# A change to a kernel

A Trainium2 kernel in Tile. Each change is traced through the code before it is run; then its result is given, and at the end why.

## The inputs

From the reference program:

~~~python
kernel_name = 'mk_decoder_preln_d2_seqx_r8_1c85c8'
~~~

The reference program's inputs, by name, type and shape:

~~~text
x: float32 [16, 128, 256]
ctx_2048: float32 [16, 128, 256]
mask_1xSxS2_ff0: float32 [1, 128, 128]
L0_attn_W_Q: float32 [16, 256, 128]
L0_attn_W_K: float32 [16, 256, 128]
L0_attn_W_V: float32 [16, 256, 128]
L0_attn_W_O: float32 [16, 128, 256]
L0_attn_b_Q: float32 [16, 128]
L0_attn_b_K: float32 [16, 128]
L0_attn_b_V: float32 [16, 128]
L0_attn_b_O: float32 [256]
L0_xattn_time_decay: float32 [256]
L0_xattn_time_first: float32 [256]
L0_ffn_router_w: float32 [16, 256]
L0_ffn_w_gate: float32 [16, 256, 176]
L0_ffn_w_up: float32 [16, 256, 176]
L0_ffn_w_down: float32 [16, 176, 256]
L0_ffn_sh_gate: float32 [256, 704]
L0_ffn_sh_up: float32 [256, 704]
L0_ffn_sh_down: float32 [704, 256]
L0_ffn_sh_gate_w: float32 [256, 1]
L1_attn_g_q: float32 [256]
L1_attn_Wq: float32 [256, 256]
L1_attn_bq: float32 [256]
L1_attn_g_kv: float32 [256]
L1_attn_Wkv: float32 [256, 512]
L1_attn_bkv: float32 [512]
L1_attn_g_head: float32 [16]
L1_attn_Wo: float32 [256, 256]
L1_attn_bo: float32 [256]
L1_xattn_Wq: float32 [256, 2048]
L1_xattn_bq: float32 [2048]
L1_xattn_Wk: float32 [256, 512]
L1_xattn_bk: float32 [512]
L1_xattn_Wv: float32 [256, 512]
L1_xattn_bv: float32 [512]
L1_xattn_Wo: float32 [2048, 256]
L1_xattn_qn_w: float32 [128]
L1_xattn_kn_w: float32 [128]
L1_ffn_w_gate: float32 [832, 256]
L1_ffn_w_up: float32 [832, 256]
L1_ffn_w_down: float32 [256, 832]
~~~

## The kernel

This version passes the check below. Parts that the changes do not touch are left out, as marked.

~~~python
import math
from contextlib import ExitStack
import concourse.bass as bass
import concourse.tile as tile
from concourse import mybir
from concourse.masks import make_identity
from concourse._compat import with_exitstack
F32 = mybir.dt.float32
BF16 = mybir.dt.bfloat16
AF = mybir.ActivationFunctionType
ALU = mybir.AluOpType
AX = mybir.AxisListType
PSUM = bass.MemoryType.PSUM
P = 128
B = 16
S = 128
D = 256
NK = D // P
G = 4
NG = B // G
GT = G * S
H = 16
DH = 128
HD1 = 16
NKV = 4
E = 16
TOPK = 4
IMOE = 176
NE = E * IMOE
NEJ = NE // P
ISH = 704
SHJ = (ISH + P - 1) // P
IFF = 832
FFJ = (IFF + P - 1) // P
LN_EPS = 1e-5
ATT_EPS = 1.1920928955078125e-07
RMS_EPS = 1e-6
Q_EPS = 1e-5
IGNORE = -100000.0
NEG = -1e38
MAGIC = 12582912.0
RSQ = 1.0 / math.sqrt(DH)
@with_exitstack
def decoder(ctx, tc, a, out):
    nc = tc.nc
    V, A, PE, GP = nc.vector, nc.scalar, nc.tensor, nc.gpsimd
    const = ctx.enter_context(tc.tile_pool(name="const", bufs=1))
    wpool = ctx.enter_context(tc.tile_pool(name="weights", bufs=1))
    accp = ctx.enter_context(tc.tile_pool(name="acc", bufs=1, space=PSUM))
    psp = ctx.enter_context(tc.tile_pool(name="ps", bufs=6, space=PSUM))
    def ps4(name):
        return psp.tile([P, 4, P], F32, tag="ps", name=name)
    def ps1(name):
        return psp.tile([P, 512], F32, tag="ps", name=name)
    def accumulator(name):
        return accp.tile([P, NK, GT], F32, tag="acc", name=name)
    xt = []
# ... lines 58 to 72 left out
    bQ = vector_load("L0_attn_b_Q", [P, H])
    bK = vector_load("L0_attn_b_K", [P, H])
    bV = vector_load("L0_attn_b_V", [P, H])
    bO = vector_load("L0_attn_b_O", [P, NK])
    wo = wpool.tile([P, H, D], F32, tag="w4", name="wo")
    nc.sync.dma_start(wo, a["L0_attn_W_O"].rearrange("h e d -> e h d"))
    ident = const.tile([P, P], F32, name="ident")
# ... lines 80 to 82 left out
    ones = const.tile([P, P], F32, name="ones")
# ... lines 84 to 96 left out
    bq1 = broadcast_load("L1_attn_bq", D)
    bkv1 = broadcast_load("L1_attn_bkv", 2 * D)
    bo1 = broadcast_load("L1_attn_bo", D)
    bqx = vector_load("L1_xattn_bq", [P, H])
    bvx = vector_load("L1_xattn_bv", [P, NKV])
    bkx = broadcast_load("L1_xattn_bk", NKV * DH)
    qnw = vector_load("L1_xattn_qn_w", [P, 1])
    knw = vector_load("L1_xattn_kn_w", [P, 1])
    mask = const.tile([P, S], F32, name="mask")
    nc.scalar.dma_start(mask, a["mask_1xSxS2_ff0"][0])
    wq1 = const.tile([P, NK, D], F32, name="wq1")
    wkv1 = const.tile([P, NK, 2 * D], F32, name="wkv1")
    wo1 = const.tile([P, NK, D], F32, name="wo1")
    for w, name in ((wq1, "L1_attn_Wq"), (wkv1, "L1_attn_Wkv"), (wo1, "L1_attn_Wo")):
        nc.scalar.dma_start(w, a[name].rearrange("(k p) n -> p k n", p=P))
    def rsqrt(pool, src, shape, eps_, tag, scale=1.0):
        r = pool.tile(list(shape), F32, tag=tag, name=tag)
        A.activation(r, src, AF.Sqrt, bias=eps[eps_], scale=scale)
        V.reciprocal(r, r)
        return r
    def norm_stats(pool, g):
        st = pool.tile([P, G, 6], F32, tag="bnst", name="bnst")
        mv = pool.tile([P, G, 2], F32, tag="bnmv", name="bnmv")
        for t in range(G):
            V.bn_stats(st[:, t, :], xt[g * G + t])
            V.bn_aggr(mv[:, t, :], st[:, t, :])
        return mv, rsqrt(pool, mv[:, :, 1], [P, G], LN_EPS, "rstd")
    def norm_rows(pool, g, t, mv, scale):
        h = pool.tile([P, D], F32, tag="hrow", name="hrow", bufs=2)
        V.tensor_scalar(h, xt[g * G + t], mv[:, t, 0:1], scale[:, t : t + 1], ALU.subtract, ALU.mult)
        return h
    def norm_T(pool, g, mv, scale, dst):
        pts = [ps4("lnT") for _ in range(NK)]
        for t in range(G):
            h = norm_rows(pool, g, t, mv, scale)
            for k in range(NK):
                PE.transpose(pts[k][:, t, :], h[:, k * P : (k + 1) * P], ident)
        for k in range(NK):
            nc.any.tensor_copy(dst(k), pts[k])
    def layernorm_T(pool, g, bufs=2):
        hT = pool.tile([P, NK, GT], F32, tag="hT", name="hT", bufs=bufs)
        mv, rstd = norm_stats(pool, g)
        norm_T(pool, g, mv, rstd, lambda k: hT[:, k, :].rearrange("p (t s) -> p t s", t=G))
        return hT
    def add_back(g, yT, gate=None):
        for t in range(G):
            pb = ps1("addb")
            for k in range(NK):
                PE.transpose(pb[:, k * P : (k + 1) * P], yT[:, k, t * S : (t + 1) * S], ident)
            x = xt[g * G + t]
            if gate is None:
                V.tensor_tensor(x, x, pb[:, :D], ALU.add)
            else:
# ... lines 150 to 225 stand in the diff
        for k in range(NK):
            nc.sync.dma_start(
                w[:, k, :].rearrange("p (e i) -> p e i", e=E),
                a[name][:, k * P : (k + 1) * P, :].rearrange("e p i -> p e i"),
            )
    wd = wpool.tile([P, NEJ, D], F32, tag="w3", name="wd")
    nc.sync.dma_start(wd, a["L0_ffn_w_down"].rearrange("e i d -> (e i) d").rearrange("(j p) d -> p j d", p=P))
    wsh = wpool.tile([P, 2 * NK * ISH + SHJ * D], F32, tag="w4", name="wsh")
    wsg = wsh[:, : NK * ISH].rearrange("p (k i) -> p k i", k=NK)
    wsu = wsh[:, NK * ISH : 2 * NK * ISH].rearrange("p (k i) -> p k i", k=NK)
    wsd = wsh[:, 2 * NK * ISH :].rearrange("p (j d) -> p j d", d=D)
    nc.sync.dma_start(wsg, a["L0_ffn_sh_gate"].rearrange("(k p) i -> p k i", p=P))
    nc.sync.dma_start(wsu, a["L0_ffn_sh_up"].rearrange("(k p) i -> p k i", p=P))
# ... lines 239 to 244 left out
    with tc.tile_pool(name="wkv", bufs=2, reuse_waits="tile") as wkp:
# ... lines 246 to 256 left out
        for g in range(NG):
            mv, rstd = norm_stats(wkp, g)
            kp = [wkp.tile([P, G, SP], F32, tag=f"kp{k}", name=f"kp{k}") for k in range(NK)]
            norm_T(wkp, g, mv, rstd, lambda k: kp[k][:, :, 1:])
            yT = wkp.tile([P, NK, GT], F32, tag="yT", name="yT")
            for k in range(NK):
# ... lines 263 to 286 left out
                aa, aa0, _ = padded("aa", None)
                V.tensor_tensor_scan(flat(aa), flat(e1b), flat(ev), 0.0, ALU.mult, ALU.add)
                bb, bb0, _ = padded("bb", None)
# ... lines 290 to 311 left out
    with tc.tile_pool(name="moe", bufs=2, reuse_waits="tile") as mp:
        sel = mp.tile([E, NE], F32, name="sel", bufs=1)
        GP.memset(sel, 1.0)
        GP.affine_select(
            out=sel, in_=sel, pattern=[[1, NE]], compare_op=ALU.is_ge, fill=0.0,
            base=0, channel_multiplier=-IMOE,
        )
        GP.affine_select(
            out=sel, in_=sel, pattern=[[-1, NE]], compare_op=ALU.is_ge, fill=0.0,
            base=IMOE - 1, channel_multiplier=IMOE,
        )
        notfirst = mp.tile([P, G, E], F32, name="notfirst", bufs=1)
        V.memset(notfirst, 1.0)
# ... lines 325 to 331 stand in the diff
                for k in range(NK):
                    PE.matmul(
                        plg[:, t, : E + 1], hT[:, k, t * S : (t + 1) * S], rw[:, k, :],
                        start=k == 0, stop=k == NK - 1,
                    )
            lg = small("lg", [P, G, E + 1])
            V.tensor_copy(lg, plg[:, :, : E + 1])
            nmax = small("rmax", [P, G])
            V.tensor_reduce(nmax, lg[:, :, :E], AX.X, ALU.max, negate=True)
            pr = small("pr", [P, G, E])
            V.tensor_tensor(pr, lg[:, :, :E], last_dim(nmax, E), ALU.add)
            A.activation(pr, pr, AF.Exp)
            rs = small("rrs", [P, G])
# ... lines 345 to 347 left out
            sg = small("sg", [P, G])
# ... lines 349 to 361 left out
            V.tensor_tensor_scan(
                rank.rearrange("p t e -> p (t e)"), notfirst.rearrange("p t e -> p (t e)"),
                eq.rearrange("p t e -> p (t e)"), 0.0, ALU.mult, ALU.add,
            )
            V.tensor_tensor(rank, rank, last_dim(left, E), ALU.is_le)
            V.tensor_tensor(eq, eq, rank, ALU.mult)
            V.tensor_tensor(gt, gt, eq, ALU.add)
            comb = small("comb", [P, G, E])
            V.tensor_tensor(comb, pr, gt, ALU.mult)
            tot = small("tot", [P, G])
            V.tensor_reduce(tot, comb, AX.X, ALU.add)
# ... lines 373 to 412 stand in the diff
    nc.sync.dma_start(wkvx[:, 0], a["L1_xattn_Wk"].rearrange("(k p) n -> p k n", p=P))
    nc.sync.dma_start(wkvx[:, 1], a["L1_xattn_Wv"].rearrange("(k p) n -> p k n", p=P))
    wox = wpool.tile([P, H, D], F32, tag="w3", name="wox")
    nc.sync.dma_start(wox, a["L1_xattn_Wo"].rearrange("(h p) n -> p h n", p=P))
    wff = wpool.tile([P, 2, NK, IFF], F32, tag="w4", name="wff")
    nc.sync.dma_start(wff[:, 0], a["L1_ffn_w_gateT"].rearrange("(k p) n -> p k n", p=P))
    nc.sync.dma_start(wff[:, 1], a["L1_ffn_w_upT"].rearrange("(k p) n -> p k n", p=P))
    with tc.tile_pool(name="l1", bufs=2, reuse_waits="tile") as wk1:
        for k in range(NK):
            V.tensor_scalar_mul(wq1[:, k, :], wq1[:, k, :], gq1[:, k : k + 1])
            V.tensor_scalar_mul(wkv1[:, k, :], wkv1[:, k, :], gkv1[:, k : k + 1])
        gh = wk1.tile([P, 1], F32, name="gh", bufs=1)
        V.memset(gh, 0.0)
        for i in range(4):
            nc.sync.dma_start(gh[32 * i : 32 * i + HD1, :], a["L1_attn_g_head"])
        V.tensor_tensor(gh, gh, gh, ALU.mult)
        V.tensor_scalar_mul(gh, gh, 1.0 / math.sqrt(HD1))
        spread = []
        for i in range(2):
# ... lines 432 to 584 stand in the diff
        nc.sync.dma_start(wdr[:, : FFJ - 1, :], a["L1_ffn_w_downT"][: (FFJ - 1) * P, :].rearrange("(j p) d -> p j d", p=P))
        GP.memset(wdr[:, FFJ - 1, :], 0.0)
        nc.sync.dma_start(wdr[:nlast, FFJ - 1, :], a["L1_ffn_w_downT"][(FFJ - 1) * P :, :])
        def flat2(v):
            return v.rearrange("p k n -> p (k n)")
# ... lines 590 to 596 stand in the diff
            pm = ps1("wsum")
            PE.matmul(pm[:, 0:1], ones, part, start=True, stop=True)
            mean = fp.tile([P, 1], F32, tag=f"{tag}m", name=f"{tag}m", bufs=1)
            V.tensor_scalar(mean, pm[:, 0:1], 1.0 / (IFF * D), Q_EPS, ALU.mult, ALU.max)
            inv = fp.tile([P, 1], F32, tag=f"{tag}i", name=f"{tag}i", bufs=1)
            V.reciprocal(inv, mean)
            w = fp.tile(list(shape), BF16, tag=tag, name=tag, bufs=1)
            tmp = fp.tile([P, FFJ * D], F32, tag="wtmp", name="wtmp", bufs=1)
            n = src.shape[1]
            to_ints(flat2(w), src, inv, -1.0, 1.0, tmp[:, :n])
            return w, mean
        wgq, mg = quantised(flat2(wff[:, 0]), [P, NK, IFF], "wgq")
        wuq, mu = quantised(flat2(wff[:, 1]), [P, NK, IFF], "wuq")
        wdq, md = quantised(flat2(wdr), [P, FFJ, D], "wdq")
        def act_quant(src, n, tag):
            step = fp.tile([P, 1], F32, tag=f"{tag}st", name=f"{tag}st")
            V.tensor_reduce(step, src, AX.X, ALU.max, apply_absolute_value=True)
            V.tensor_scalar_max(step, step, Q_EPS)
            sc = fp.tile([P, 1], F32, tag=f"{tag}sc", name=f"{tag}sc")
            V.reciprocal(sc, step)
            V.tensor_scalar_mul(sc, sc, 127.0)
            V.tensor_scalar_mul(step, step, 1.0 / 127.0)
            tmp = fp.tile([P, n], F32, tag=f"{tag}tmp", name=f"{tag}tmp")
            q = fp.tile([P, n], BF16, tag=f"{tag}q", name=f"{tag}q")
            to_ints(q, src, sc, -128.0, 127.0, tmp)
            return q, step
        def transposed(q, n, tag):
            nj = (n + P - 1) // P
            pq = psp.tile([P, nj, P], BF16, tag="ps", name=f"{tag}pT")
            qT = fp.tile([P, nj, P], BF16, tag=f"{tag}T", name=f"{tag}T")
            for j in range(nj):
                m = min(P, n - j * P)
                PE.transpose(pq[:m, j, :], q[:, j * P : j * P + m], ident_b)
            full = n // P
            nc.any.tensor_copy(qT[:, :full, :], pq[:, :full, :])
            if full < nj:
                m = n - full * P
# ... lines 634 to 671 stand in the diff
        return np.ascontiguousarray(v.reshape(n, P).T)
    r = {k: np.asarray(v) for k, v in i.items()}
    r["ctxT"] = r.pop("ctx_2048").reshape(B * S, D).T
    for k in ("L0_attn_b_Q", "L0_attn_b_K", "L0_attn_b_V", "L1_xattn_bq"):
        r[k] = columns(r[k], H)
    for k in ("L0_attn_b_O", "L0_xattn_time_decay", "L0_xattn_time_first", "L1_attn_g_q", "L1_attn_g_kv"):
        r[k] = columns(r[k], NK)
    r["L1_xattn_bv"] = columns(r["L1_xattn_bv"], NKV)
    for k in ("L1_xattn_qn_w", "L1_xattn_kn_w", "L1_attn_g_head"):
        r[k] = r[k].reshape(-1, 1)
    r["L0_ffn_router"] = np.concatenate([r.pop("L0_ffn_router_w").T, r.pop("L0_ffn_sh_gate_w")], axis=1)
    for k in ("gate", "up", "down"):
# ... lines 684 to 699 left out
~~~

## The check

Each version is built for the chip and then run in the instruction-level simulator with its race detector on. The run must end, and the outputs must be finite and agree with the reference within bounds. A version can fail by a data race, a semaphore race, a deadlock, NaN or inf, wrong values, a read of memory that it has not written, or a refusal by the build. The simulator fills memory that was never written with NaN and refuses most reads of bytes that still belong to an earlier tile. Tile gives a tile its slot at its first write; tiles of one tag take their slots in the order in which the code first writes them, while other ready work may be reordered; a deadlock over slots is found when the kernel is built.

## Change 1, to the kernel above

~~~diff
--- before.py
+++ after.py
@@ -150,76 +150,111 @@
                 V.scalar_tensor_tensor(x, pb[:, :D], gate[:, t : t + 1], x, ALU.mult, ALU.add)
     def last_dim(v, n):
         return v.unsqueeze(len(v.shape)).to_broadcast(list(v.shape) + [n])
-    def softmax_T(pool, sc, scale_rows=True):
+    def softmax(pool, sc, bufs):
         nmax = pool.tile([P, 4], F32, tag="nmax", name="nmax", bufs=3)
         V.tensor_reduce(nmax, sc, AX.X, ALU.max, negate=True)
-        p = pool.tile([P, 4, S], F32, tag="prob", name="prob", bufs=2)
-        rs = pool.tile([P, 4], F32, tag="rsum", name="rsum", bufs=3)
+        p = pool.tile([P, 4, S], F32, tag="prob", name="prob", bufs=bufs)
+        rs = pool.tile([P, 4], F32, tag="rsum", name="rsum", bufs=4)
         for i in range(4):
             A.activation(p[:, i, :], sc[:, i, :], AF.Exp, bias=nmax[:, i : i + 1], accum_out=rs[:, i : i + 1])
-        if scale_rows:
-            V.reciprocal(rs, rs)
-            V.tensor_tensor(p, p, last_dim(rs, S), ALU.mult)
+        return p, rs
+    def normalised(p, rs):
+        V.reciprocal(rs, rs)
+        V.tensor_tensor(p, p, last_dim(rs, S), ALU.mult)
+    def heads_T(pool, p):
         pt = ps4("pT")
         for i in range(4):
             PE.transpose(pt[:, i, :], p[:, i, :], ident)
-        pT = pool.tile([P, 4, S], F32, tag="probT", name="probT", bufs=2)
+        pT = pool.tile([P, 4, S], F32, tag="probT", name="probT")
         nc.any.tensor_copy(pT, pt)
-        return pT, rs
+        return pT
+    def pipeline(n, stages):
+        for step in range(n + max(lag for _, lag in stages)):
+            for f, lag in stages:
+                if 0 <= step - lag < n:
+                    f(step - lag)
+    NQ = H // 4
+    def place(u):
+        return u // (NQ * G), u // G % NQ, u % G
     with tc.tile_pool(name="l0", bufs=2, reuse_waits="tile") as wk0:
-        for g in range(NG):
-            hT = layernorm_T(wk0, g)
-            acc = accumulator("acc_l0")
-            for hq in range(H // 4):
-                qT, kT = [], []
-                for i in range(4):
-                    h = 4 * hq + i
-                    for w, bias, dst, tag in ((wq, bQ, qT, "qT"), (wk, bK, kT, "kT")):
-                        pj = ps1("proj")
-                        for k in range(NK):
-                            PE.matmul(pj, w[:, k, h, :], hT[:, k, :], start=k == 0, stop=k == NK - 1)
-                        r = wk0.tile([P, GT], F32, tag=tag, name=tag, bufs=6)
-                        A.activation(r, pj, AF.Identity, bias=bias[:, h : h + 1])
-                        dst.append(r)
-                zT = wk0.tile([P, 4, GT], F32, tag="zT", name="zT")
-                for t in range(G):
-                    at = slice(t * S, (t + 1) * S)
-                    pv = ps1("projv")
-                    for k in range(NK):
-                        PE.matmul(
-                            pv,
-                            hT[:, k, at],
-                            wv[:, k, 4 * hq : 4 * hq + 4, :].rearrange("p h e -> p (h e)"),
-                            start=k == 0,
-                            stop=k == NK - 1,
-                        )
-                    v = wk0.tile([P, 4, DH], F32, tag="v", name="v", bufs=3)
-                    V.tensor_copy(v.rearrange("p h e -> p (h e)"), pv)
-                    psc = ps4("sc")
-                    for i in range(4):
-                        PE.matmul(psc[:, i, :], qT[i][:, at], kT[i][:, at], start=True, stop=True)
-                    sc = wk0.tile([P, 4, S], F32, tag="sc", name="sc")
-                    A.activation(sc, psc, AF.Copy, scale=RSQ)
-                    GP.affine_select(
-                        out=sc, in_=sc, pattern=[[0, 4], [-1, S]], compare_op=ALU.is_ge,
-                        fill=IGNORE, base=0, channel_multiplier=1,
-                    )
-                    pT, _ = softmax_T(wk0, sc)
-                    pz = ps4("z")
-                    for i in range(4):
-                        PE.matmul(pz[:, i, :], v[:, i, :], pT[:, i, :], start=True, stop=True)
-                    V.tensor_tensor(zT[:, :, at], pz, last_dim(bV[:, 4 * hq : 4 * hq + 4], S), ALU.add)
-                for i in range(4):
-                    h = 4 * hq + i
-                    for k in range(NK):
-                        PE.matmul(
-                            acc[:, k, :], wo[:, h, k * P : (k + 1) * P], zT[:, i, :],
-                            start=h == 0, stop=h == H - 1,
-                        )
-            yT = wk0.tile([P, NK, GT], F32, tag="yT", name="yT", bufs=1)
+        hTs, qTs, kTs, zTs, live, accs, yTs = {}, {}, {}, {}, {}, {}, {}
+        def project(g, hq, i):
+            h = 4 * hq + i
+            for w, bias, dst, tag in ((wq, bQ, qTs, "qT"), (wk, bK, kTs, "kT")):
+                pj = ps1("proj")
+                for k in range(NK):
+                    PE.matmul(pj, w[:, k, h, :], hTs[g][:, k, :], start=k == 0, stop=k == NK - 1)
+                r = wk0.tile([P, GT], F32, tag=tag, name=tag, bufs=8)
+                A.activation(r, pj, AF.Identity, bias=bias[:, h : h + 1])
+                dst[g, hq, i] = r
+        def scores(u):
+            g, hq, t = place(u)
+            at = slice(t * S, (t + 1) * S)
+            psc = ps4("sc")
+            for i in range(4):
+                PE.matmul(psc[:, i, :], qTs[g, hq, i][:, at], kTs[g, hq, i][:, at], start=True, stop=True)
+            sc = wk0.tile([P, 4, S], F32, tag="sc", name="sc")
+            A.activation(sc, psc, AF.Copy, scale=RSQ)
+            GP.affine_select(
+                out=sc, in_=sc, pattern=[[0, 4], [-1, S]], compare_op=ALU.is_ge,
+                fill=IGNORE, base=0, channel_multiplier=1,
+            )
+            pv = ps1("projv")
             for k in range(NK):
-                A.activation(yT[:, k, :], acc[:, k, :], AF.Identity, bias=bO[:, k : k + 1])
-            add_back(g, yT)
+                PE.matmul(
+                    pv, hTs[g][:, k, at], wv[:, k, 4 * hq : 4 * hq + 4, :].rearrange("p h e -> p (h e)"),
+                    start=k == 0, stop=k == NK - 1,
+                )
+            v = wk0.tile([P, 4, DH], F32, tag="v", name="v", bufs=3)
+            V.tensor_copy(v.rearrange("p h e -> p (h e)"), pv)
+            p, rs = softmax(wk0, sc, 2)
+            normalised(p, rs)
+            live[u] = p, v
+        def ahead(u):
+            g, hq, t = place(u)
+            if hq == NQ - 2 and t == 0 and g + 1 < NG:
+                hTs[g + 1] = layernorm_T(wk0, g + 1)
+            if (u // G + 1) < NG * NQ:
+                project(*place(u + G)[:2], t)
+        def turn(u):
+            p, v = live[u]
+            live[u] = heads_T(wk0, p), v
+        def values(u):
+            g, hq, t = place(u)
+            if t == 0:
+                zTs[g, hq] = wk0.tile([P, 4, GT], F32, tag="zT", name="zT")
+            pT, v = live.pop(u)
+            pz = ps4("z")
+            for i in range(4):
+                PE.matmul(pz[:, i, :], v[:, i, :], pT[:, i, :], start=True, stop=True)
+            V.tensor_tensor(
+                zTs[g, hq][:, :, t * S : (t + 1) * S], pz, last_dim(bV[:, 4 * hq : 4 * hq + 4], S), ALU.add
+            )
+        def project_out(u):
+            g, hq, i = place(u)
+            h = 4 * hq + i
+            if h == 0:
+                accs[g] = accumulator("acc_l0")
+            for k in range(NK):
+                PE.matmul(
+                    accs[g][:, k, :], wo[:, h, k * P : (k + 1) * P], zTs[g, hq][:, i, :],
+                    start=h == 0, stop=h == H - 1,
+                )
+            if h == H - 1:
+                yTs[g] = wk0.tile([P, NK, GT], F32, tag="yT", name="yT", bufs=1)
+                for k in range(NK):
+                    A.activation(yTs[g][:, k, :], accs[g][:, k, :], AF.Identity, bias=bO[:, k : k + 1])
+        def finish(u):
+            g, hq, i = place(u)
+            if hq == NQ - 1 and i == 3:
+                add_back(g, yTs[g])
+        hTs[0] = layernorm_T(wk0, 0)
+        for i in range(4):
+            project(0, 0, i)
+        pipeline(
+            NG * NQ * G,
+            [(scores, 0), (values, 2), (ahead, 0), (project_out, G + 2), (finish, G + 3), (turn, 1)],
+        )
     wg = wpool.tile([P, NK, NE], F32, tag="w1", name="wg")
     wu = wpool.tile([P, NK, NE], F32, tag="w2", name="wu")
     for w, name in ((wg, "L0_ffn_w_gate"), (wu, "L0_ffn_w_up")):
@@ -325,7 +360,8 @@
         V.memset(notfirst[:, :, 0:1], 0.0)
         def small(tag, shape):
             return mp.tile(list(shape), F32, tag=tag, name=tag)
-        for g in range(NG):
+        groups = {}
+        def route(g):
             hT = layernorm_T(mp, g)
             plg = psp.tile([P, G, 32], F32, tag="ps", name="plg")
             for t in range(G):
@@ -373,40 +409,63 @@
             V.tensor_scalar_max(tot, tot, 1e-9)
             V.reciprocal(tot, tot)
             V.tensor_tensor(comb, comb, last_dim(tot, E), ALU.mult)
+            groups[g] = hT, sg, comb
+        def route_T(g):
+            hT, sg, comb = groups[g]
             pc = ps1("pcombT")
             for t in range(G):
                 PE.transpose(pc[:E, t * S : (t + 1) * S], comb[:, t, :], ident)
             combT = small("combT", [E, GT])
             V.tensor_copy(combT, pc[:E, :])
-            def hidden(wgate, wup, c0, n, routed):
-                pg, pu = ps1("pg"), ps1("pu")
-                for w, d in ((wgate, pg), (wup, pu)):
-                    for k in range(NK):
-                        PE.matmul(d[:n, :], w[:, k, c0 : c0 + n], hT[:, k, :], start=k == 0, stop=k == NK - 1)
-                s = mp.tile([P, GT], F32, tag="silu", name="silu", bufs=3)
-                A.activation(s[:n, :], pg[:n, :], AF.Silu)
-                act = mp.tile([P, GT], F32, tag="act", name="act", bufs=3)
-                V.tensor_tensor(act[:n, :], s[:n, :], pu[:n, :], ALU.mult)
-                if routed:
-                    pw = ps1("pw")
-                    PE.matmul(pw[:n, :], sel[:, c0 : c0 + n], combT, start=True, stop=True)
-                    V.tensor_tensor(act[:n, :], act[:n, :], pw[:n, :], ALU.mult)
-                return act
-            for gate, wgate, wup, wdown, total in ((sg, wsg, wsu, wsd, ISH), (None, wg, wu, wd, NE)):
-                acc = accumulator("acc_moe")
-                nj = (total + P - 1) // P
-                for j in range(nj):
-                    n = min(P, total - j * P)
-                    act = hidden(wgate, wup, j * P, n, gate is None)
-                    for k in range(NK):
-                        PE.matmul(
-                            acc[:, k, :], wdown[:n, j, k * P : (k + 1) * P], act[:n, :],
-                            start=j == 0, stop=j == nj - 1,
-                        )
+            groups[g] = hT, sg, combT
+        NU = SHJ + NEJ
+        acts, maccs = {}, {}
+        def unit(u):
+            g, c = divmod(u, NU)
+            routed = c >= SHJ
+            j = c - SHJ if routed else c
+            n = min(P, (NE if routed else ISH) - j * P)
+            return g, c, routed, j, n
+        def hidden(u):
+            g, c, routed, j, n = unit(u)
+            if c == SHJ:
+                route_T(g)
+            if c == NU // 2 and g + 1 < NG:
+                route(g + 1)
+            hT, _, combT = groups[g]
+            cols = slice(j * P, j * P + n)
+            pg, pu = ps1("pg"), ps1("pu")
+            for w, d in ((wg if routed else wsg, pg), (wu if routed else wsu, pu)):
+                for k in range(NK):
+                    PE.matmul(d[:n, :], w[:, k, cols], hT[:, k, :], start=k == 0, stop=k == NK - 1)
+            s = mp.tile([P, GT], F32, tag="silu", name="silu", bufs=3)
+            A.activation(s[:n, :], pg[:n, :], AF.Silu)
+            act = mp.tile([P, GT], F32, tag="act", name="act", bufs=3)
+            V.tensor_tensor(act[:n, :], s[:n, :], pu[:n, :], ALU.mult)
+            if routed:
+                pw = ps1("pw")
+                PE.matmul(pw[:n, :], sel[:, cols], combT, start=True, stop=True)
+                V.tensor_tensor(act[:n, :], act[:n, :], pw[:n, :], ALU.mult)
+            acts[u] = act
+        def down(u):
+            g, c, routed, j, n = unit(u)
+            if j == 0:
+                maccs[g, routed] = accumulator("acc_moe")
+            acc, act, w = maccs[g, routed], acts.pop(u), wd if routed else wsd
+            last = j == (NEJ if routed else SHJ) - 1
+            for k in range(NK):
+                PE.matmul(acc[:, k, :], w[:n, j, k * P : (k + 1) * P], act[:n, :], start=j == 0, stop=last)
+            if last:
                 yT = mp.tile([P, NK, GT], F32, tag="yT", name="yT")
                 for k in range(NK):
                     nc.any.tensor_copy(yT[:, k, :], acc[:, k, :])
-                add_back(g, yT, gate)
+                maccs[g, routed] = yT
+        def finish(u):
+            g, c, routed, j, n = unit(u)
+            if c in (SHJ - 1, NU - 1):
+                add_back(g, maccs[g, routed], None if routed else groups[g][1])
+        route(0)
+        pipeline(NG * NU, [(hidden, 0), (down, 1), (finish, 2)])
     wqx = wpool.tile([P, NK, H * DH], F32, tag="w1", name="wqx")
     nc.sync.dma_start(wqx, a["L1_xattn_Wq"].rearrange("(k p) n -> p k n", p=P))
     wkvx = wpool.tile([P, 2, NK, NKV * DH], F32, tag="w2", name="wkvx")
@@ -432,153 +491,239 @@
             r = wk1.tile([P, 2 * H, 32], F32, tag=f"spread{i}", name=f"spread{i}", bufs=1)
             GP.memset(r, 0.0)
             spread.append(r)
-        for g in range(NG):
+        stats, hTs, sums, qkvs, heads, live, outs = {}, {}, {}, {}, {}, {}, {}
+        def start_group(g):
             mv, rstd = norm_stats(wk1, g)
             ms = wk1.tile([P, G], F32, tag="ms", name="ms")
             V.tensor_tensor(ms, mv[:, :, 1], rstd, ALU.mult)
             V.tensor_tensor(ms, ms, rstd, ALU.mult)
             rr = rsqrt(wk1, ms, [P, G], ATT_EPS, "rr")
             V.tensor_tensor(rr, rr, rstd, ALU.mult)
-            hT = wk1.tile([P, NK, GT], F32, tag="hT", name="hT")
-            norm_T(wk1, g, mv, rr, lambda k: hT[:, k, :].rearrange("p (t s) -> p t s", t=G))
-            qkv = []
-            ss = wk1.tile([P, G, 2 * H], F32, tag="ss", name="ss")
-            for t in range(G):
-                pq, pkv = ps1("pq"), ps1("pkv")
-                for w, d, n in ((wq1, pq, D), (wkv1, pkv, 2 * D)):
-                    for k in range(NK):
-                        PE.matmul(d[:, :n], hT[:, k, t * S : (t + 1) * S], w[:, k, :], start=k == 0, stop=k == NK - 1)
-                r = wk1.tile([P, 3 * D], F32, tag="qkv", name="qkv", bufs=6)
-                V.tensor_tensor(r[:, :D], pq[:, :D], bq1, ALU.add)
-                V.tensor_tensor(r[:, D:], pkv, bkv1, ALU.add)
-                sq = wk1.tile([P, 2 * H, HD1], F32, tag="sq", name="sq")
-                A.activation(sq.rearrange("p h d -> p (h d)"), r[:, : 2 * D], AF.Square)
-                V.tensor_reduce(ss[:, t, :], sq, AX.X, ALU.add)
-                qkv.append(r)
-            rh = rsqrt(wk1, ss, [P, G, 2 * H], ATT_EPS, "rh", scale=1.0 / HD1)
-            for t in range(G):
-                sp = spread[t % 2]
-                r = qkv[t]
-                V.tensor_tensor(
-                    sp[:, :, :HD1], r[:, : 2 * D].rearrange("p (h d) -> p h d", d=HD1),
-                    last_dim(rh[:, t, :], HD1), ALU.mult,
+            stats[g] = mv, rr
+            sums[g] = wk1.tile([P, G, 2 * H], F32, tag="ss", name="ss")
+        def norm_group(g):
+            mv, rr = stats.pop(g)
+            hTs[g] = wk1.tile([P, NK, GT], F32, tag="hT", name="hT")
+            norm_T(wk1, g, mv, rr, lambda k: hTs[g][:, k, :].rearrange("p (t s) -> p t s", t=G))
+        def project(g, t):
+            pq, pkv = ps1("pq"), ps1("pkv")
+            for w, d, n in ((wq1, pq, D), (wkv1, pkv, 2 * D)):
+                for k in range(NK):
+                    PE.matmul(d[:, :n], hTs[g][:, k, t * S : (t + 1) * S], w[:, k, :], start=k == 0, stop=k == NK - 1)
+            r = wk1.tile([P, 3 * D], F32, tag="qkv", name="qkv", bufs=9)
+            V.tensor_tensor(r[:, :D], pq[:, :D], bq1, ALU.add)
+            V.tensor_tensor(r[:, D:], pkv, bkv1, ALU.add)
+            sq = wk1.tile([P, 2 * H, HD1], F32, tag="sq", name="sq")
+            A.activation(sq.rearrange("p h d -> p (h d)"), r[:, : 2 * D], AF.Square)
+            V.tensor_reduce(sums[g][:, t, :], sq, AX.X, ALU.add)
+            qkvs[g * G + t] = r
+        def head_norms(g):
+            sums[g] = rsqrt(wk1, sums[g], [P, G, 2 * H], ATT_EPS, "rh", scale=1.0 / HD1)
+        def split_heads(b):
+            sp = spread[b % 2]
+            V.tensor_tensor(
+                sp[:, :, :HD1], qkvs[b][:, : 2 * D].rearrange("p (h d) -> p h d", d=HD1),
+                last_dim(sums[b // G][:, b % G, :], HD1), ALU.mult,
+            )
+            pqT, pkT = ps4("pqT"), ps4("pkT")
+            for d, o in ((pqT, 0), (pkT, H)):
+                for c in range(4):
+                    PE.transpose(d[:, c, :], sp[:, o + 4 * c : o + 4 * c + 4, :].rearrange("p h d -> p (h d)"), ident)
+            qT = wk1.tile([P, 4, S], F32, tag="qT", name="qT")
+            V.tensor_scalar_mul(qT, pqT, gh)
+            kT = wk1.tile([P, 4, S], F32, tag="kT", name="kT")
+            A.copy(kT, pkT)
+            heads[b] = qT, kT
+        def ahead(u):
+            b, i = divmod(u, 4)
+            g, at = divmod(u, 4 * G)
+            if i == 1 and b + 1 < B:
+                split_heads(b + 1)
+            if g + 1 < NG:
+                if at == 0:
+                    start_group(g + 1)
+                elif at == 2:
+                    norm_group(g + 1)
+                elif at in (4, 6, 8, 10):
+                    project(g + 1, (at - 4) // 2)
+                elif at == 11:
+                    head_norms(g + 1)
+        def scores(u):
+            b, i = divmod(u, 4)
+            qT, kT = heads[b]
+            rows = slice(32 * i, 32 * i + HD1)
+            psc = ps4("sc")
+            for c in range(4):
+                PE.matmul(psc[:, c, :], qT[rows, c, :], kT[rows, c, :], start=True, stop=True)
+            live[u] = softmax(wk1, psc, 3)
+        def turn(u):
+            p, rs = live[u]
+            live[u] = heads_T(wk1, p), rs
+        def values(u):
+            b, i = divmod(u, 4)
+            if i == 0:
+                outs[b] = ps1("po"), wk1.tile([P, 4, 4], F32, tag="rsa", name="rsa")
+            po, rsa = outs[b]
+            pT, rs = live.pop(u)
+            V.tensor_copy(rsa[:, :, i], rs)
+            for c in range(4):
+                h = 4 * c + i
+                PE.matmul(
+                    po[:, h * HD1 : (h + 1) * HD1], pT[:, c, :],
+                    qkvs[b][:, 2 * D + h * HD1 : 2 * D + (h + 1) * HD1], start=True, stop=True,
                 )
-                pqT, pkT = ps4("pqT"), ps4("pkT")
-                for d, o in ((pqT, 0), (pkT, H)):
-                    for c in range(4):
-                        PE.transpose(d[:, c, :], sp[:, o + 4 * c : o + 4 * c + 4, :].rearrange("p h d -> p (h d)"), ident)
-                qT = wk1.tile([P, 4, S], F32, tag="qT", name="qT")
-                V.tensor_scalar_mul(qT, pqT, gh)
-                kT = wk1.tile([P, 4, S], F32, tag="kT", name="kT")
-                A.copy(kT, pkT)
-                po = ps1("po")
-                rsa = wk1.tile([P, 4, 4], F32, tag="rsa", name="rsa")
-                for i in range(4):
-                    rows = slice(32 * i, 32 * i + HD1)
-                    psc = ps4("sc")
-                    for c in range(4):
-                        PE.matmul(psc[:, c, :], qT[rows, c, :], kT[rows, c, :], start=True, stop=True)
-                    pT, rs = softmax_T(wk1, psc, scale_rows=False)
-                    V.tensor_copy(rsa[:, :, i], rs)
-                    for c in range(4):
-                        h = 4 * c + i
-                        PE.matmul(
-                            po[:, h * HD1 : (h + 1) * HD1], pT[:, c, :],
-                            r[:, 2 * D + h * HD1 : 2 * D + (h + 1) * HD1], start=True, stop=True,
-                        )
+        def scale_out(u):
+            b, i = divmod(u, 4)
+            if i == 3:
+                po, rsa = outs[b]
                 V.reciprocal(rsa, rsa)
                 z = wk1.tile([P, H, HD1], F32, tag="z", name="z")
                 V.tensor_tensor(
                     z, po[:, :D].rearrange("p (h d) -> p h d", d=HD1),
                     last_dim(rsa.rearrange("p c i -> p (c i)"), HD1), ALU.mult,
                 )
+                outs[b] = z.rearrange("p h d -> p (h d)")
+                GP.tensor_tensor(xt[b], xt[b], bo1, ALU.add)
+        def turn_out(u):
+            b, i = divmod(u, 4)
+            if i == 3:
                 pz = ps1("pzT")
                 for k in range(NK):
-                    PE.transpose(pz[:, k * P : (k + 1) * P], z.rearrange("p h d -> p (h d)")[:, k * P : (k + 1) * P], ident)
+                    PE.transpose(pz[:, k * P : (k + 1) * P], outs[b][:, k * P : (k + 1) * P], ident)
                 zT = wk1.tile([P, NK, S], F32, tag="zT", name="zT")
                 nc.any.tensor_copy(zT.rearrange("p k s -> p (k s)"), pz[:, :D])
+                outs[b] = zT
+        def project_out(u):
+            b, i = divmod(u, 4)
+            if i == 3:
+                zT = outs.pop(b)
                 py = ps1("py")
                 for k in range(NK):
                     PE.matmul(py[:, :D], zT[:, k, :], wo1[:, k, :], start=k == 0, stop=k == NK - 1)
-                x = xt[g * G + t]
-                GP.tensor_tensor(x, x, bo1, ALU.add)
-                V.tensor_tensor(x, x, py[:, :D], ALU.add)
+                V.tensor_tensor(xt[b], xt[b], py[:, :D], ALU.add)
+        start_group(0)
+        norm_group(0)
+        for t in range(G):
+            project(0, t)
+        head_norms(0)
+        split_heads(0)
+        pipeline(
+            4 * B,
+            [(scores, 0), (values, 2), (ahead, 0), (project_out, 5), (turn_out, 4), (scale_out, 3), (turn, 1)],
+        )
     with tc.tile_pool(name="x1", bufs=2, reuse_waits="tile") as wkx:
         qkw = wkx.tile([P, 1], F32, name="qkw", bufs=1)
         V.tensor_tensor(qkw, qnw, knw, ALU.mult)
         V.tensor_scalar_mul(qkw, qkw, RSQ)
-        for g in range(NG):
-            cT = wkx.tile([P, NK, GT], F32, tag="cT", name="cT")
-            nc.sync.dma_start(cT, a["ctxT"][:, g * GT : (g + 1) * GT].rearrange("(k p) n -> p k n", p=P))
-            hT = layernorm_T(wkx, g, bufs=1)
-            ks, vs = [], []
-            kss = wkx.tile([P, G, NKV], F32, tag="kss", name="kss")
+        hTs, kTs, vs, qTs, rqs, zTs, live, accs, yTs = {}, {}, {}, {}, {}, {}, {}, {}, {}
+        raw, csums, cTs, rks = {}, {}, {}, {}
+        def context(g, t):
+            if t == 0:
+                cTs[g] = wkx.tile([P, NK, GT], F32, tag="cT", name="cT")
+                nc.sync.dma_start(cTs[g], a["ctxT"][:, g * GT : (g + 1) * GT].rearrange("(k p) n -> p k n", p=P))
+                csums[g] = wkx.tile([P, G, NKV], F32, tag="kss", name="kss")
+            pk, pv = ps1("pk"), ps1("pv")
+            for w, d in ((0, pk), (1, pv)):
+                for k in range(NK):
+                    PE.matmul(d, cTs[g][:, k, t * S : (t + 1) * S], wkvx[:, w, k, :], start=k == 0, stop=k == NK - 1)
+            kr = wkx.tile([P, NKV, DH], F32, tag="kr", name="kr", bufs=4)
+            V.tensor_tensor(kr.rearrange("p h e -> p (h e)"), pk, bkx, ALU.add)
+            v = wkx.tile([P, NKV, DH], F32, tag="v", name="v", bufs=8)
+            nc.any.tensor_copy(v.rearrange("p h e -> p (h e)"), pv)
+            sq = wkx.tile([P, GT], F32, tag="sq", name="sq")
+            for n in range(NKV):
+                A.activation(sq[:, n * DH : (n + 1) * DH], kr[:, n, :], AF.Square, accum_out=csums[g][:, t, n : n + 1])
+            raw[g, t] = kr
+            vs[g, t] = v
+        def context_T(g, t):
+            if t == 0:
+                kTs[g] = wkx.tile([P, NKV, GT], F32, tag="kT", name="kT", bufs=1)
+                rks[g] = rsqrt(wkx, csums[g], [P, G, NKV], RMS_EPS, "rk", scale=1.0 / DH)
+            kr = raw.pop((g, t))
+            V.tensor_tensor(kr, kr, last_dim(rks[g][:, t, :], DH), ALU.mult)
+            pkT = ps4("pkT")
+            for n in range(NKV):
+                PE.transpose(pkT[:, n, :], kr[:, n, :], ident)
+            nc.any.tensor_copy(kTs[g][:, :, t * S : (t + 1) * S], pkT)
+        def project(g, n, i):
+            h = 4 * n + i
+            if i == 0:
+                rqs[g, n] = psp.tile([P, G, 4], F32, tag="ps", name="pss")
+            pss = rqs[g, n]
+            pj = ps1("proj")
+            for k in range(NK):
+                PE.matmul(pj, wqx[:, k, h * DH : (h + 1) * DH], hTs[g][:, k, :], start=k == 0, stop=k == NK - 1)
+            r = wkx.tile([P, GT], F32, tag="qT", name="qT", bufs=8)
+            V.tensor_scalar(r, pj, bqx[:, h : h + 1], qkw, ALU.add, ALU.mult)
+            sq = wkx.tile([P, GT], F32, tag="sq", name="sq")
+            A.activation(sq, pj, AF.Square, bias=bqx[:, h : h + 1])
             for t in range(G):
-                pk, pv = ps1("pk"), ps1("pv")
-                for w, d in ((0, pk), (1, pv)):
-                    for k in range(NK):
-                        PE.matmul(d, cT[:, k, t * S : (t + 1) * S], wkvx[:, w, k, :], start=k == 0, stop=k == NK - 1)
-                kr = wkx.tile([P, NKV, DH], F32, tag="kr", name="kr", bufs=5)
-                V.tensor_tensor(kr.rearrange("p h e -> p (h e)"), pk, bkx, ALU.add)
-                v = wkx.tile([P, NKV, DH], F32, tag="v", name="v", bufs=5)
-                nc.any.tensor_copy(v.rearrange("p h e -> p (h e)"), pv)
-                sq = wkx.tile([P, GT], F32, tag="sq", name="sq")
-                for n in range(NKV):
-                    A.activation(sq[:, n * DH : (n + 1) * DH], kr[:, n, :], AF.Square, accum_out=kss[:, t, n : n + 1])
-                ks.append(kr)
-                vs.append(v)
-            rk = rsqrt(wkx, kss, [P, G, NKV], RMS_EPS, "rk", scale=1.0 / DH)
-            kT = wkx.tile([P, NKV, GT], F32, tag="kT", name="kT", bufs=1)
-            for t in range(G):
-                V.tensor_tensor(ks[t], ks[t], last_dim(rk[:, t, :], DH), ALU.mult)
-                pkT = ps4("pkT")
-                for n in range(NKV):
-                    PE.transpose(pkT[:, n, :], ks[t][:, n, :], ident)
-                nc.any.tensor_copy(kT[:, :, t * S : (t + 1) * S], pkT)
-            acc = accumulator("acc_x1")
-            for n in range(NKV):
-                qT = []
-                pss = psp.tile([P, G, 4], F32, tag="ps", name="pss")
-                for i in range(4):
-                    h = 4 * n + i
-                    pj = ps1("proj")
-                    for k in range(NK):
-                        PE.matmul(pj, wqx[:, k, h * DH : (h + 1) * DH], hT[:, k, :], start=k == 0, stop=k == NK - 1)
-                    r = wkx.tile([P, GT], F32, tag="qT", name="qT", bufs=5)
-                    V.tensor_scalar(r, pj, bqx[:, h : h + 1], qkw, ALU.add, ALU.mult)
-                    sq = wkx.tile([P, GT], F32, tag="sq", name="sq")
-                    A.activation(sq, pj, AF.Square, bias=bqx[:, h : h + 1])
-                    for t in range(G):
-                        PE.matmul(pss[:, t, i : i + 1], sq[:, t * S : (t + 1) * S], ones[:, 0:1], start=True, stop=True)
-                    qT.append(r)
-                rq = rsqrt(wkx, pss, [P, G, 4], RMS_EPS, "rq", scale=1.0 / DH)
-                zT = wkx.tile([P, 4, GT], F32, tag="zT", name="zT", bufs=1)
-                for t in range(G):
-                    at = slice(t * S, (t + 1) * S)
-                    psc = ps4("sc")
-                    for i in range(4):
-                        PE.matmul(psc[:, i, :], qT[i][:, at], kT[:, n, at], start=True, stop=True)
-                    sc = wkx.tile([P, 4, S], F32, tag="sc", name="sc")
-                    for i in range(4):
-                        V.scalar_tensor_tensor(sc[:, i, :], psc[:, i, :], rq[:, t, i : i + 1], mask, ALU.mult, ALU.add)
-                    pT, _ = softmax_T(wkx, sc)
-                    pz = ps4("z")
-                    PE.matmul(
-                        pz.rearrange("p h q -> p (h q)"), vs[t][:, n, :], pT.rearrange("p h q -> p (h q)"),
-                        start=True, stop=True,
-                    )
-                    A.activation(zT[:, :, at], pz, AF.Identity, bias=bvx[:, n : n + 1])
-                for i in range(4):
-                    h = 4 * n + i
-                    for k in range(NK):
-                        PE.matmul(
-                            acc[:, k, :], wox[:, h, k * P : (k + 1) * P], zT[:, i, :],
-                            start=h == 0, stop=h == H - 1,
-                        )
-            yT = wkx.tile([P, NK, GT], F32, tag="yT", name="yT", bufs=1)
+                PE.matmul(pss[:, t, i : i + 1], sq[:, t * S : (t + 1) * S], ones[:, 0:1], start=True, stop=True)
+            if i == 3:
+                rqs[g, n] = rsqrt(wkx, pss, [P, G, 4], RMS_EPS, "rq", scale=1.0 / DH)
+            qTs[g, n, i] = r
+        def scores(u):
+            g, n, t = place(u)
+            if n == 0:
+                context_T(g, t)
+            at = slice(t * S, (t + 1) * S)
+            psc = ps4("sc")
+            for i in range(4):
+                PE.matmul(psc[:, i, :], qTs[g, n, i][:, at], kTs[g][:, n, at], start=True, stop=True)
+            sc = wkx.tile([P, 4, S], F32, tag="sc", name="sc")
+            for i in range(4):
+                V.scalar_tensor_tensor(sc[:, i, :], psc[:, i, :], rqs[g, n][:, t, i : i + 1], mask, ALU.mult, ALU.add)
+            p, rs = softmax(wkx, sc, 2)
+            normalised(p, rs)
+            live[u] = p
+        def ahead(u):
+            g, n, t = place(u)
+            if g + 1 < NG:
+                if n == NKV - 2:
+                    context(g + 1, t)
+                    if t == 0:
+                        hTs[g + 1] = layernorm_T(wkx, g + 1)
+            if (u // G + 1) < NG * NKV:
+                project(*place(u + G)[:2], t)
+        def turn(u):
+            live[u] = heads_T(wkx, live[u])
+        def values(u):
+            g, n, t = place(u)
+            if t == 0:
+                zTs[g, n] = wkx.tile([P, 4, GT], F32, tag="zT", name="zT")
+            pz = ps4("z")
+            PE.matmul(
+                pz.rearrange("p h q -> p (h q)"), vs[g, t][:, n, :], live.pop(u).rearrange("p h q -> p (h q)"),
+                start=True, stop=True,
+            )
+            A.activation(zTs[g, n][:, :, t * S : (t + 1) * S], pz, AF.Identity, bias=bvx[:, n : n + 1])
+        def project_out(u):
+            g, n, i = place(u)
+            h = 4 * n + i
+            if h == 0:
+                accs[g] = accumulator("acc_x1")
             for k in range(NK):
-                nc.any.tensor_copy(yT[:, k, :], acc[:, k, :])
-            add_back(g, yT)
+                PE.matmul(
+                    accs[g][:, k, :], wox[:, h, k * P : (k + 1) * P], zTs[g, n][:, i, :],
+                    start=h == 0, stop=h == H - 1,
+                )
+            if h == H - 1:
+                yTs[g] = wkx.tile([P, NK, GT], F32, tag="yT", name="yT", bufs=1)
+                for k in range(NK):
+                    nc.any.tensor_copy(yTs[g][:, k, :], accs[g][:, k, :])
+        def finish(u):
+            g, n, i = place(u)
+            if n == NKV - 1 and i == 3:
+                add_back(g, yTs[g])
+        for t in range(G):
+            context(0, t)
+        hTs[0] = layernorm_T(wkx, 0)
+        for i in range(4):
+            project(0, 0, i)
+        pipeline(
+            NG * NKV * G,
+            [(scores, 0), (values, 2), (ahead, 0), (project_out, G + 2), (finish, G + 3), (turn, 1)],
+        )
     with tc.tile_pool(name="ff", bufs=2, reuse_waits="tile") as fp:
         wdr = fp.tile([P, FFJ, D], F32, name="wdr", bufs=1)
         nlast = IFF - (FFJ - 1) * P
@@ -590,7 +735,7 @@
         def to_ints(dst, src, scale, lo, hi, tmp):
             V.tensor_scalar(tmp, src, scale, MAGIC, ALU.mult, ALU.add)
             V.tensor_scalar(tmp, tmp, MAGIC + hi, MAGIC + lo, ALU.min, ALU.max)
-            V.tensor_scalar(dst, tmp, -MAGIC, None, ALU.add)
+            A.activation(dst, tmp, AF.Copy, bias=-MAGIC)
         def quantised(src, shape, tag):
             part = fp.tile([P, 1], F32, tag=f"{tag}s", name=f"{tag}s", bufs=1)
             V.tensor_reduce(part, src, AX.X, ALU.add, apply_absolute_value=True)
@@ -634,38 +779,47 @@
                 nc.any.tensor_copy(qT[:m, full, :], pq[:m, full, :])
             return qT
         half = IFF // 2
-        for g in range(NG):
-            mv, rstd = norm_stats(fp, g)
-            for t in range(G):
-                x = xt[g * G + t]
-                h = norm_rows(fp, g, t, mv, rstd)
-                xq, dx = act_quant(h, D, "xq")
-                xqT = transposed(xq, D, "xq")
-                dg = fp.tile([P, 1], F32, tag="dg", name="dg")
-                V.tensor_tensor(dg, dx, mg, ALU.mult)
-                du = fp.tile([P, 1], F32, tag="du", name="du")
-                V.tensor_tensor(du, dx, mu, ALU.mult)
-                hh = fp.tile([P, IFF], F32, tag="hh", name="hh")
-                for c in range(2):
-                    cols = slice(c * half, (c + 1) * half)
-                    pg, pu = ps1("pg"), ps1("pu")
-                    for w, d in ((wgq, pg), (wuq, pu)):
-                        for k in range(NK):
-                            PE.matmul(d[:, :half], xqT[:, k, :], w[:, k, cols], start=k == 0, stop=k == NK - 1)
-                    s = fp.tile([P, half], F32, tag="s", name="s")
-                    A.activation(s, pg[:, :half], AF.Silu, scale=dg)
-                    V.scalar_tensor_tensor(hh[:, cols], pu[:, :half], du, s, ALU.mult, ALU.mult)
-                hq, dh = act_quant(hh, IFF, "hq")
-                hqT = transposed(hq, IFF, "hq")
-                py = ps1("py")
-                for j in range(FFJ):
-                    m = min(P, IFF - j * P)
-                    PE.matmul(py[:, :D], hqT[:m, j, :], wdq[:m, j, :], start=j == 0, stop=j == FFJ - 1)
-                dd = fp.tile([P, 1], F32, tag="dd", name="dd")
-                V.tensor_tensor(dd, dh, md, ALU.mult)
-                o = fp.tile([P, D], F32, tag="o", name="o")
-                V.scalar_tensor_tensor(o, py[:, :D], dd, x, ALU.mult, ALU.add)
-                nc.sync.dma_start(out[g * G + t], o)
+        norms, first, second = {}, {}, {}
+        def start(b):
+            if b % G == 0:
+                norms[b // G] = norm_stats(fp, b // G)
+            mv, rstd = norms[b // G]
+            first[b] = act_quant(norm_rows(fp, b // G, b % G, mv, rstd), D, "xq")
+        def first_T(b):
+            xq, dx = first[b]
+            dg = fp.tile([P, 1], F32, tag="dg", name="dg")
+            V.tensor_tensor(dg, dx, mg, ALU.mult)
+            du = fp.tile([P, 1], F32, tag="du", name="du")
+            V.tensor_tensor(du, dx, mu, ALU.mult)
+            first[b] = transposed(xq, D, "xq"), dg, du
+        def inner(b):
+            xqT, dg, du = first.pop(b)
+            hh = fp.tile([P, IFF], F32, tag="hh", name="hh")
+            for c in range(2):
+                cols = slice(c * half, (c + 1) * half)
+                pg, pu = ps1("pg"), ps1("pu")
+                for w, d in ((wgq, pg), (wuq, pu)):
+                    for k in range(NK):
+                        PE.matmul(d[:, :half], xqT[:, k, :], w[:, k, cols], start=k == 0, stop=k == NK - 1)
+                s = fp.tile([P, half], F32, tag="s", name="s")
+                A.activation(s, pg[:, :half], AF.Silu, scale=dg)
+                V.scalar_tensor_tensor(hh[:, cols], pu[:, :half], du, s, ALU.mult, ALU.mult)
+            second[b] = act_quant(hh, IFF, "hq")
+        def second_T(b):
+            hq, dh = second[b]
+            second[b] = transposed(hq, IFF, "hq"), dh
+        def outer(b):
+            hqT, dh = second.pop(b)
+            py = ps1("py")
+            for j in range(FFJ):
+                m = min(P, IFF - j * P)
+                PE.matmul(py[:, :D], hqT[:m, j, :], wdq[:m, j, :], start=j == 0, stop=j == FFJ - 1)
+            dd = fp.tile([P, 1], F32, tag="dd", name="dd")
+            V.tensor_tensor(dd, dh, md, ALU.mult)
+            o = fp.tile([P, D], F32, tag="o", name="o")
+            V.scalar_tensor_tensor(o, py[:, :D], dd, xt[b], ALU.mult, ALU.add)
+            nc.sync.dma_start(out[b], o)
+        pipeline(B, [(first_T, 1), (outer, 4), (start, 0), (inner, 2), (second_T, 3)])
 def _laid_out(i):
     import numpy as np
     def columns(v, n):
~~~

### Trace

1. Hunks in order.
 - l0: softmax is split into `softmax`/`normalised`/`heads_T`; `pipeline` and `place` are added; qT and kT go from 6 to 8 buffers; `rsum` goes to 4.
 - moe: `route`, `route_T`, `hidden`, `down`, `finish` with lags 0, 1, 2; tags act, silu, yT, acc, hT.
 - l1: per-head-quarter units with lags 0 to 5; qkv goes from 6 to 9, prob from 2 to 3; `po` and `rsa` live across steps.
 - x1: hT 1 to 2, v 5 to 8, kr 5 to 4, qT 5 to 8, zT 1 to 2; `pss` lives across steps.
 - ff: last op of `to_ints` moves to `A.activation(dst, tmp, AF.Copy, bias=-MAGIC)`; five stages with lags 0 to 4.

2. l0 slots. A step s runs scores(s), values(s-2), ahead(s), project_out(s-6), finish(s-7), turn(s-1). v[s] takes the slot of v[s-3], whose reader values(s-3) ran at step s-1: closed with 3 buffers. prob[s] needs prob[s-2], last read by turn(s-2) at step s-1. For zT, block B is first written at step 4B+2, and block B-1 is read at steps 4B+2 to 4B+5; block B+1 opens at 4B+6 and takes that slot. Two buffers suffice.

3. Does an l0 `project` read a missing hT? For g=0, hq=3, `place(u + G)` gives (1, 0), and hTs[1] was made at hq=2, t=0. The last block is stopped by `(u // G + 1) < NG * NQ`. The qT of the next block take slots of the block before, already scored. Names and bytes exist.

4. l0 accumulator. `accumulator` is 2*512*4 = 4096 B, two banks, and `ps` has six, so PSUM is 8 banks as before. accs[1] starts one step after accs[0] was copied to yT at h=15. Each `acc[:, k, :]` owns a bank, so `start=h == 0` clears only its own group's bits.

5. moe trips. SHJ=6, NEJ=22, NU=28. At c=5 down copies to yT, then c=6 opens the next acc. `route_T(g)` at c=6 precedes the first `sel` matmul. `route(g + 1)` at c=14 needs hT slot 2 while hT[g] is still read until c=27; hT[g-1] was finished. finish at c=5 runs with hidden c=7 and `groups[g][1]` is still sg. At c=27, finish runs in g+1, c=1, and adds only to xt of g. The tail n = 704-640 = 64 is used alike in hidden and down.

6. l1 trips. Can two live `po` tiles starve `ps`? po[b] lives from step 4b+2 to scale_out at 4b+6, and po[b+1] opens at 4b+6, before scale_out. With two lnT or pq/pkv that is four of six slots, and psc goes free after its exp, which depends on earlier code only. rsa needs two. rs[u] is read at step u+2, three live of 4. qkv index 4g+7 takes the slot of 4g-2, read for the last time early in group g. head_norms at 11 follows projects at 4, 6, 8, 10, and split_heads of the next group comes at 13. No cycle here.

7. x1 lifetimes. kr: four from context at n=2, read by context_T at the next n=0, so 4 is exact. v: two groups of 4, so 8. kT with one buffer: context_T(g+1, 0) comes after scores(g, 3, 3) in code order. rq[next] is written after scores t=3 has read the current one's predecessor. Order is sound, but some buffers of x1 grew; does x1 still fit?

8. x1 pool in bytes per partition: cT 2*4096 = 8192; hT 2*4096 = 8192; hrow 2*1024 = 2048; kr 4*2048 = 8192; v 8*2048 = 16384; sq 2*2048 = 4096; kT 8192; qT 8*2048 = 16384; sc 4096; prob 4096; probT 4096; zT 2*8192 = 16384; yT 4096. The sum is 104448, without the small statistics tiles. Before the change the same list gives 81920.

9. What is open beside it. `weights` has one slot per tag, sized to the largest tile: w1 `[P, NK, NE]` = 2*2816*4 = 22528; w2 22528; w3 `[P, NEJ, D]` = 22*256*4 = 22528; w4 = (2*2*704 + 6*256)*4 = 17408. Sum 84992. These pools stay open through `ctx.enter_context`.

10. Constants in print: ident and ones 1024; bq1, bkv1, bo1 4096; bkx 2048; mask 512; wq1, wkv1, wo1 8192; small vectors 288. Sum 16160. The allocation of `xt` is left out, but its 16 entries of [128, 256] are operands of vector and GpSimd instructions, and GpSimd cannot reach PSUM, so they sit in SBUF: 1024 B each as F32, 16384.

11. Total: 84992 + 16160 + 16384 + 104448 = 221984. The Trainium skill's SBUF page gives 224 KiB active, about 208 KiB = 212992 usable after the descriptor scratch. The excess is 8992 B. The version before gives 199456 and fits. Were xt held in a 2-byte type, the total would be 213792, still 800 over. Only if the 16 KiB scratch were not reserved would 221984 go under 229376.

12. Other pools. l0: hT 8192, hrow 2048, qT, kT and zT 49152, v 6144, sc, prob and probT 12288, yT 4096, in all 81920; with 117536 static, 199456: room. l1 comes to about 73 KB. x1 is the only one over.

13. ff. Step order is first_T(b-1), outer(b-4), start(b), inner(b-2), second_T(b-3). dh of b is made at step b+2 and read at b+4, before inner(b+2) takes its slot. dg: two live. `AF.Copy` with bias -12582912 on integers held near MAGIC is exact in the ScalarE's fp32 affine, and a bf16 holds integers up to 128 exactly. Legal operands.

14. Weighing. The pipelines' order, names and slot counts hold in every pool. The one fault is space: x1 asks for 22528 B more than before and goes past the usable partition size by about 9 KB, on every schedule and before any simulation. The forecast is that the build refuses the kernel for lack of SBUF when pool `x1` is placed; the remaining doubt is the size of the reserve and the unprinted constants, which can only add.

Verdict before the run: the build refuses it (chance of passing: 15 in 100).

### Result

The version was refused by the build.

~~~text
ValueError: Not enough space for pool "x1" with 102.9375 kb per partition, max_allocated=0 in MemoryType.SB. There was 92.34375 kb per partition left
  Pool allocated at kernel.py:614
  line 851, in kernel: decoder(tc, args, out)
~~~

## Trying a fix

Steps 8 to 11 and 14 found it: `x1` asks 102.9375 kb against 92.34375 kb left, so 10848 B must go. `cT` needs one buffer, its readers long done; `hT` too, once the next layernorm follows the group's last `project`. That frees 16384 B.

~~~diff
--- before.py
+++ after.py
@@ -620,5 +620,5 @@
         def context(g, t):
             if t == 0:
-                cTs[g] = wkx.tile([P, NK, GT], F32, tag="cT", name="cT")
+                cTs[g] = wkx.tile([P, NK, GT], F32, tag="cT", name="cT", bufs=1)
                 nc.sync.dma_start(cTs[g], a["ctxT"][:, g * GT : (g + 1) * GT].rearrange("(k p) n -> p k n", p=P))
                 csums[g] = wkx.tile([P, G, NKV], F32, tag="kss", name="kss")
@@ -682,8 +682,8 @@
                 if n == NKV - 2:
                     context(g + 1, t)
-                    if t == 0:
-                        hTs[g + 1] = layernorm_T(wkx, g + 1)
             if (u // G + 1) < NG * NKV:
                 project(*place(u + G)[:2], t)
+            if g + 1 < NG and n == NKV - 2 and t == G - 1:
+                hTs[g + 1] = layernorm_T(wkx, g + 1, bufs=1)
         def turn(u):
             live[u] = heads_T(wkx, live[u])
@@ -718,5 +718,5 @@
         for t in range(G):
             context(0, t)
-        hTs[0] = layernorm_T(wkx, 0)
+        hTs[0] = layernorm_T(wkx, 0, bufs=1)
         for i in range(4):
             project(0, 0, i)
~~~

The pool falls from 105408 to 89024 B, under the 94560 B left. The last read of `hTs[g]` is `project(g, 3, 3)`, now ahead of the layernorm that takes its slot, and `hTs[g + 1]` is first read one step later, at `n == 3`. `cT` is refilled two blocks after its last read or more. The `ff` pool, by its printed tiles, stays smaller. What remains is a fault in the pipelines that the refusal hid, such as a wait cycle over the six `ps` slots. Chance of passing: 85 in 100.

The patched version was refused by the build.

~~~text
ValueError: Not enough space for pool "x1" with 94.9375 kb per partition, max_allocated=0 in MemoryType.SB. There was 92.34375 kb per partition left
  Pool allocated at kernel.py:614
  line 851, in kernel: decoder(tc, args, out)
~~~

### A second try, on top of the first

The first try named the right fault but fell short. `[P, NK, GT]` in F32 is 2 * 512 * 4 = 4096 B per buffer, so dropping one `cT` and one `hT` frees 8192 B, not 16384: the request went from 102.9375 to 94.9375 kb. Against 92.34375 kb left, 2.59375 kb or 2656 B are still missing, still from the buffers change 1 added in `x1`. Two scratch tags of 2048 B per buffer can each give one up. `sc` is written and read within a single `scores`, where `softmax` is its last reader. `sq` is written and read within one `project`, and in `context` only `accum_out` is used. Either alone is too little; both give 4096 B. The tags `zT`, `qT`, `kr` and `v` hold data across steps and need their counts in this order if no write is to wait for readers that stand later in the code.

~~~diff
--- before.py
+++ after.py
@@ -631,5 +631,5 @@
             v = wkx.tile([P, NKV, DH], F32, tag="v", name="v", bufs=8)
             nc.any.tensor_copy(v.rearrange("p h e -> p (h e)"), pv)
-            sq = wkx.tile([P, GT], F32, tag="sq", name="sq")
+            sq = wkx.tile([P, GT], F32, tag="sq", name="sq", bufs=1)
             for n in range(NKV):
                 A.activation(sq[:, n * DH : (n + 1) * DH], kr[:, n, :], AF.Square, accum_out=csums[g][:, t, n : n + 1])
@@ -656,5 +656,5 @@
             r = wkx.tile([P, GT], F32, tag="qT", name="qT", bufs=8)
             V.tensor_scalar(r, pj, bqx[:, h : h + 1], qkw, ALU.add, ALU.mult)
-            sq = wkx.tile([P, GT], F32, tag="sq", name="sq")
+            sq = wkx.tile([P, GT], F32, tag="sq", name="sq", bufs=1)
             A.activation(sq, pj, AF.Square, bias=bqx[:, h : h + 1])
             for t in range(G):
@@ -671,5 +671,5 @@
             for i in range(4):
                 PE.matmul(psc[:, i, :], qTs[g, n, i][:, at], kTs[g][:, n, at], start=True, stop=True)
-            sc = wkx.tile([P, 4, S], F32, tag="sc", name="sc")
+            sc = wkx.tile([P, 4, S], F32, tag="sc", name="sc", bufs=1)
             for i in range(4):
                 V.scalar_tensor_tensor(sc[:, i, :], psc[:, i, :], rqs[g, n][:, t, i : i + 1], mask, ALU.mult, ALU.add)
~~~

The request becomes 97216 - 4096 = 93120 B, or 90.9375 kb, which fits in 92.34375 kb with 1440 B over. Each new wait, on `sc` or on `sq`, is for reads or writes that stand earlier in the code and need no later tile, so it closes no cycle. The printed `ff` tiles come to about 55 kb. The remaining risk is a deadlock over the `ps` slots or a value fault that the refusal for space has hidden so far. Chance of passing: 88 in 100.

The patched version passed the check.

The run confirms that the build accepts `x1` and that the simulated outputs pass; the patched version was not run on a chip. The patch cures the space fault. It gives up second buffers of `cT`, `hT`, `sc` and `sq`, and the early start of the next layernorm. The first try's "frees 16384 B" is 8192 B, as the second says, so its pool fell to 97216 B and not to 89024 B. "need their counts" is false for `qT`: seven suffice, an alternative to one cut.

## Why change 1 failed

A pool must fit in what the open pools leave. The message states that rule, and it holds before any instruction order is considered. The usable size per partition after the descriptor scratch comes from the Trainium skill's SBUF page. Before the change, `x1` finished one group, and within it one block of heads, before it prepared the next, so the smaller counts of `v`, `qT`, `zT` and `hT` kept it within the space.

On a chip. The build refuses this version, so no program exists and nothing reaches a chip.

The trace in hindsight. The forecast was right, for the right cause; steps 8 to 11 decided it.

Step 14, "about 9 KB": the excess is 10848 B. The computed 8992 lacks 960 B of small tiles and 896 B of static space. Step 10 counts its small vectors as 288 B without padding; padded to 32 B each they take 384 B, so likely 96 B of the 896 is that padding and most of the rest is unprinted constants. Step 14's "22528 B more than before" leaves out the fourth `rsum` buffer, padded to 32 B; the growth is 22560 B.

Step 6, "read for the last time early in group g": `qkvs` entry 4g-2 is last read by values at step 16g-3, before group g begins at 16g. This is harmless.

Step 10 inferred the left-out `xt` as F32; step 11 showed that even a 2-byte type stays 800 B over.

The doubt about the reserve is likely settled: 117536 + 94560 = 212096, which is 896 below 212992, so the 16 KiB is withheld. The doubt about the pipelines' order, which the refusal had hidden, is answered for the patched version, which passed the check.

To carry over. When a change raises `bufs`, enlarges tiles or adds tags in an SBUF pool, add up that pool in bytes, small tiles padded to 32 B, beside every pool still open, against the usable SBUF size after the descriptor scratch.
